# A change to a kernel

A Trainium2 kernel in raw Bass. Each change is traced through the code before it is run; then its result is given, and at the end why.

## The inputs

From the reference program:

~~~python
kernel_name = 'mk_prb_d1_jaxref_r4_11a083'
~~~

The reference program's inputs, by name, type and shape:

~~~text
L0_attn_x: float32 [16, 1024, 256]
L0_attn_Wk: float32 [256, 256]
L0_attn_bk: float32 [256]
L0_attn_Wv: float32 [256, 256]
L0_attn_bv: float32 [256]
L0_attn_Wq: float32 [256, 256]
L0_attn_bq: float32 [256]
L0_attn_Wkp: float32 [256, 256]
L0_attn_bkp: float32 [256]
L0_attn_Wqp: float32 [256, 256]
L0_attn_bqp: float32 [256]
L0_attn_phase_scale: float32 [256]
L0_attn_ln_g: float32 [256]
L0_attn_ln_b: float32 [256]
L0_attn_Wo: float32 [256, 256]
L0_attn_bo: float32 [256]
L0_ffn_Wr: float32 [8, 256]
L0_ffn_Wqkv: float32 [8, 256, 384]
L0_ffn_Wo: float32 [8, 128, 256]
~~~

## The kernel

This version passes the check below. Parts that the changes do not touch are left out, as marked.

~~~python
from contextlib import ExitStack
import numpy as np
import concourse.bass as bass
import concourse.mybir as mybir
F32 = mybir.dt.float32
F32R = mybir.dt.float32r
BF16 = mybir.dt.bfloat16
I32 = mybir.dt.int32
I16 = mybir.dt.int16
U32 = mybir.dt.uint32
ALU = mybir.AluOpType
ACT = mybir.ActivationFunctionType
AX = mybir.AxisListType
P = 128
NB, SEQ, D = 16, 1024, 256
NTOK = NB * SEQ
CH = 64
FC = D // P
HALF = 512
TPH = HALF // P
TPB = SEQ // P
UNITS = NB * (SEQ // HALF) * FC
PAIRS = UNITS - 4
HALVES = UNITS // 2
E, HP, ROT = 8, 128, 64
RH = ROT // 2
K = SEQ // 8
GROW = D + 3 * RH
QW = 3 * HP + 1
EPS = 1e-5
TWO_PI = float(2 * np.pi)
ROUND = float(1.5 * 2 ** 23)
MASKED = -1e30
SCALE = float(HP) ** -0.5
EXPERT_UNITS = NB * E
def build(nc, x, Wk, bk, Wv, bv, Wq, bq, Wkp, bkp, Wqp, bqp, phase_scale, ln_g, ln_b, Wo, bo, Wr, Wqkv, Wfo,
          rope, out):
    with ExitStack() as ctx:
        def sb(name, shape, dt=F32):
            return ctx.enter_context(nc.sbuf_tensor(name, shape, dt))
        def sem(name):
            return ctx.enter_context(nc.semaphore(name))
        xn_rows = nc.dram_tensor("xn_rows", [NTOK, GROW], F32, kind="Internal").ap()
        logit_rows = nc.dram_tensor("logit_rows", [2, NB, E, SEQ], F32, kind="Internal").ap()
        ident = sb("ident", [P, P])
# ... lines 46 to 59 left out
        w_split = sb("w_split", [P, 3, 2, 2, D], F32R)
# ... lines 61 to 67 left out
        wr_t = sb("wr_t", [P, 2, E])
# ... lines 69 to 73 left out
        row_area = sb("row_area", [P, max(2 * TPB * GROW, E * 2 * QW)])
        xn_sb = row_area[:, 0:2 * TPB * GROW].rearrange("p (s t w) -> p s t w", s=2, t=TPB)
        w_qkv = row_area[:, 0:E * 2 * QW].rearrange("p (e h j) -> p e h j", e=E, h=2)
        base_sb = sb("base_sb", [P, 2, TPB, D])
        xn_hi = sb("xn_hi", [P, 2, FC, HALF], F32R)
        xn_lo = sb("xn_lo", [P, 2, FC, HALF], F32R)
        bn = sb("bn", [P, 2, 2, 6])
        mv = sb("mv", [P, 2, 2, 2])
        ve = sb("ve", [P, 2, 2])
# ... lines 83 to 107 left out
        row_ids = sb("row_ids", [P, EXPERT_UNITS], I32)
        w_fo = x_sb[:, 0].rearrange("p t d -> p (t d)").rearrange("p (e d) -> p e d", e=E)
        trig_flat = trig[:, :, :, :, :].rearrange("p s c n t -> p (s c n t)")
        tanh_flat = tanhs[:, :, :, :].rearrange("p s n t -> p (s n t)")
        xg = trig_flat[:, 0:4 * GROW].rearrange("p (s w) -> p s w", s=4)
        xp = trig_flat[:, 4 * GROW:4 * GROW + 4 * D].rearrange("p (s w) -> p s w", s=4)
        xg_t = trig_flat[:, 3072:3584].rearrange("p (s c k) -> p s c k", s=2, c=2)
        qkv = retr_sq[:, :, :, :].rearrange("p s c t -> p (s c t)")[:, 0:4 * QW].rearrange("p (s w) -> p s w", s=4)
        qk_t = tanh_flat[:, 512:1024].rearrange("p (s n w) -> p s n w", s=2, n=2)
        probs = tanh_flat[:, 1024:1280].rearrange("p (s w) -> p s w", s=2)
        probs_t = tanh_flat[:, 1280:1536].rearrange("p (s w) -> p s w", s=2)
        av_t = tanh_flat[:, 1536:1792].rearrange("p (s w) -> p s w", s=2)
        ids_in = sb("ids_in", [P, 4], I32)
        ids_out = sb("ids_out", [P, 4], I32)
        turn_a = sb("turn_a", [P, 2, 2, 2, RH])
        turn_b = sb("turn_b", [P, 2, 2, 2, RH])
        neg_max = sb("neg_max", [P, 2])
        scratch_s = sb("scratch_s", [P, K])
        row_sum = sb("row_sum", [P, 4])
        gate_e = sb("gate_e", [P, 4])
        denom = sb("denom", [P, 1])
        row_scale = sb("row_scale", [P, 2])
        ps = [ctx.enter_context(nc.psum_tensor(f"bank{i}", [P, 512], F32)) for i in range(8)]
        w_in, vec_in, bo_in, wr_in, rope_in, ffn_in, wfo_in = [sem(n) for n in
            ("w_in", "vec_in", "bo_in", "wr_in", "rope_in", "ffn_in", "wfo_in")]
# ... lines 133 to 151 left out
        lg_in, exp_done, gate_step, top_step, ids_mm, ids_done, row_base_set, wr_col_done = [sem(n) for n in (
            "lg_in", "exp_done", "gate_step", "top_step", "ids_mm", "ids_done", "row_base_set",
            "wr_col_done")]
        gathered = [sem(f"gathered{i}") for i in range(4)]
        scattered = [sem(f"scattered{i}") for i in range(4)]
        (ids_in_set, ids_out_set, xg_mm, xgt_done, qkv_mm, turn_done, rope_done, qkv_done,
         gate_done, qkt_mm, qkt_done, score_mm, max_done, prob_done, probt_mm, probt_done, av_mm,
         av_done, xp_mm, denom_done, scale_done, xp_done) = [sem(n) for n in (
            "ids_in_set", "ids_out_set", "xg_mm", "xgt_done", "qkv_mm", "turn_done", "rope_done",
            "qkv_done", "gate_done", "qkt_mm", "qkt_done", "score_mm", "max_done", "prob_done",
            "probt_mm", "probt_done", "av_mm", "av_done", "xp_mm", "denom_done", "scale_done", "xp_done")]
        block = ctx.enter_context(nc.Block())
        def wait(eng, s, count):
            if not isinstance(count, int) or count > 0:
                eng.wait_ge(s, count)
        def settle(eng, passed):
            eng.sem_inc(passed, 1)
        def run_steps(eng, step, begin=-4):
            for s in range(begin, 8):
                step(s // 8, s % 8, s)
            with eng.Fori(1, UNITS // 8 - 1) as k:
                for m in range(8):
                    step(k, m, None)
            for s in range(UNITS - 8, UNITS + 7):
                step(s // 8, s % 8, s)
        def has(s, lo, hi):
            return s is None or lo <= s < hi
        def run_expert_steps(eng, step):
            for i in range(-3, 4):
                step(i // 4, i % 4, i)
            with eng.Fori(1, EXPERT_UNITS // 4 - 1) as k:
                for m in range(4):
                    step(k, m, None)
            for i in range(EXPERT_UNITS - 4, EXPERT_UNITS + 3):
                step(i // 4, i % 4, i)
        x_tiles = x.rearrange("b (t p) d -> b p t d", p=P)
        out_tiles = out.rearrange("b (t p) d -> b p t d", p=P)
        out_rows = out.rearrange("b t d -> (b t) d")
        xn_tiles = xn_rows.rearrange("(b t p) d -> b p t d", b=NB, p=P)
        @block.sync
        def _(sp):
            def load_x(b, slot, i):
                sp.dma_start(x_sb[:, slot, 2 * i:2 * i + 2], x_tiles[b][:, 2 * i:2 * i + 2]
                             ).then_inc(x_in[slot][i], 16)
            for n, w in enumerate((Wk, Wq, Wkp, Wqp, Wv, Wo)):
                sp.dma_start(w_nat[:, n], w.rearrange("(a p) d -> p a d", p=P)).then_inc(w_in, 16)
            for n, v in enumerate((bk, bq, bkp, bqp, bv, phase_scale, ln_g, ln_b)):
                sp.dma_start(vec_rows[2 * n:2 * n + 2, :], v.rearrange("(a p) -> a p", p=P)).then_inc(vec_in, 16)
            sp.dma_start(bo_row[:, :], bo.rearrange("(a n) -> a n", a=1)).then_inc(bo_in, 16)
            sp.dma_start(wr_nat[:, :], Wr).then_inc(wr_in, 16)
            for i in range(TPB // 2):
                load_x(0, 0, i)
            for slot in range(2):
                sp.dma_start(xn_sb[:, slot, :, D:GROW], rope.rearrange("(t p) d -> p t d", p=P)
                             ).then_inc(rope_in, 16)
            for i in range(TPB // 2):
                load_x(1, 1, i)
            def step(k, m, s):
                b = 2 * k + m // 4
                slot = (m // 4) % 2
                if s == UNITS:
                    for half in range(2):
                        sp.wait_ge(lg_out[half], 32 * NB)
                    sp.wait_ge(trig_done, 2 * UNITS)
                    for part, place in enumerate((lg, gate)):
                        sp.dma_start(place, logit_rows[part].rearrange("b e t -> (b e) t")).then_inc(lg_in, 16)
                if m % 4 == 1 and has(s, 0, UNITS):
                    sp.wait_ge(xn_done, 8 * b + 8)
                    if s is not None and s < 4:
                        sp.wait_ge(rope_in, 32)
                    sp.dma_start(xn_tiles[b], xn_sb[:, slot]).then_inc(xn_out[slot], 16)
                if m % 2 == 1 and has(s, 1, UNITS):
                    half = m // 2 % 2
                    sp.wait_ge(lg_copied, 4 * k + m // 2 + 1)
                    for part in range(2):
                        sp.dma_start(logit_rows[part, b][:, half * HALF:(half + 1) * HALF],
                                     lg_sb[part * E:(part + 1) * E, half, :]).then_inc(lg_out[half], 16)
                if has(s, 2, UNITS - 6):
                    xb = 2 * k + (m - 2) // 4
                    sp.wait_ge(base1_done, 8 * k + m - 1)
                    load_x(xb + 2, ((m - 2) // 4) % 2, (m - 2) % 4)
                if m % 2 == 0 and has(s, 8, UNITS + 7):
                    h_b, j = 2 * k + (m - 8) // 4, ((m - 8) // 2) % 2
                    sp.wait_ge(final_done, 4 * (4 * k + (m - 8) // 2) + 4)
                    sp.dma_start(out_tiles[h_b][:, TPH * j:TPH * j + TPH, :],
                                 base_sb[:, ((m - 8) // 4) % 2, TPH * j:TPH * j + TPH, :]).then_inc(out_out[j], 16)
            run_steps(sp, step)
            sp.wait_ge(base_done, UNITS)
            sp.dma_start(w_fo, Wfo.rearrange("e j d -> j e d")).then_inc(wfo_in, 16)
            for j in range(2):
                sp.wait_ge(xn_out[j], 16 * NB // 2)
            for e in range(E):
                sp.dma_start(w_qkv[:, e, :, 0:3 * HP], Wqkv[e].rearrange("(h p) j -> p h j", p=P)
                             ).then_inc(ffn_in, 16)
            for j in range(2):
                sp.wait_ge(out_out[j], 16 * NB)
        @block.tensor
        def _(pe):
# ... lines 250 to 287 left out
            K_BANK, Q_BANK, TP_BANK, LG_BANK = ps[0], ps[1], ps[4], ps[5]
            def step(k, m, s):
                u = 8 * k + m
                b = 2 * k + m // 4
                j, f = (m // 2) % 2, m % 2
                slot = (m // 4) % 2
                if has(s, 0, UNITS):
                    wait(pe, lo_done, u - m % 2 + 2)
                    for n, bank, ready in ((0, K_BANK, k_mm), (1, Q_BANK, q_mm), (2, ps[2 + m % 2], v_mm)):
                        if n < 2:
                            wait(pe, tanh_done, 2 * u - 1 + n)
                        else:
                            wait(pe, bound_done, u - 1)
                        for g, (wp, part) in enumerate(((0, xn_lo), (1, xn_hi), (0, xn_hi))):
                            for c in range(2):
                                mm = pe.matmul(bank[:, :], w_split[:, n, c, wp, f * P:(f + 1) * P],
                                               part[:, j, c, :], start=(g + c == 0), stop=(g + c == 3))
                        mm.then_inc(ready, 1)
                    if m % 2 == 0:
                        wait(pe, lg_copied, 4 * k + m // 2)
                    for c in range(2):
                        mm = pe.matmul(LG_BANK[0:2 * E, :], wr_split[:, c, :, :].rearrange("p h e -> p (h e)"),
                                       (xn_lo, xn_hi)[m % 2][:, j, c, :], start=(m % 2 + c == 0),
                                       stop=(m % 2 + c == 2))
                    if m % 2 == 1:
                        mm.then_inc(lg_mm, 1)
                if has(s, -3, PAIRS + 1):
                    q, mq = u - 1, (m - 1) % 8
                    wait(pe, xn_done, 2 * q + 10)
                    wait(pe, hi_done, q + 4)
                    for t in range(2):
                        for c in range(2):
                            mm = pe.transpose(TP_BANK[:, c * D + t * P:c * D + (t + 1) * P],
                                              xn_sb[:, (mq // 4 + 1) % 2, 2 * (mq % 4) + t, c * P:(c + 1) * P],
                                              ident[:, :])
                    mm.then_inc(tp_mm, 1)
                first = m % 2 == 0
                if has(s, 4, UNITS + 4):
                    h, mh = 4 * k + (m - (4 if first else 5)) // 2, ((m - (4 if first else 5)) // 2) % 2
                    wait(pe, square_done, 2 * h + 2)
                    for t in range(0, 2) if first else range(2, 4):
                        bank = ps[6 + t % 2]
                        wait(pe, proj_done, 4 * h + t - 1)
                        for c in range(2):
                            pe.matmul(bank[:, 0:D + 1], retr[:, mh, c, t * P:(t + 1) * P], wo_c[:, c, :],
                                      start=(c == 0), stop=(c == 1))
                        for c in range(2):
                            mm = pe.matmul(bank[:, D + 1:D + 2], retr_sq[:, mh, c, t * P:(t + 1) * P],
                                           ones[:, 0:1], start=(c == 0), stop=(c == 1))
                        mm.then_inc(proj_mm, 1)
            run_steps(pe, step)
            pe.wait_ge(top_step, 64)
            pe.wait_ge(proj_done, 4 * HALVES)
            pe.transpose(ps[0][:, 0:P], picked[:, :], ident[:, :]).then_inc(ids_mm, 1)
            pe.wait_ge(ids_done, 1)
            pe.wait_ge(wfo_in, 16)
            pe.wait_ge(ffn_in, 16 * E)
            pe.wait_ge(wr_col_done, 1)
            def expert_step(k, m, i):
                n = 4 * k + m
                if has(i, 0, EXPERT_UNITS):
                    wait(pe, xgt_done, n + 1)
                    for c in range(2):
                        mm = pe.matmul(ps[1][:, 0:QW], xg_t[:, m % 2, c, :], w_qkv[:, k // 4, c, :],
                                       start=(c == 0), stop=(c == 1))
                    mm.then_inc(qkv_mm, 1)
                if has(i, 1, EXPERT_UNITS + 1):
                    wait(pe, rope_done, n)
                    for t in range(2):
                        mm = pe.transpose(ps[2][:, t * K:(t + 1) * K], qkv[:, (m - 1) % 4, t * HP:(t + 1) * HP],
                                          ident[:, :])
                    mm.then_inc(qkt_mm, 1)
                if has(i, 2, EXPERT_UNITS + 2):
                    wait(pe, prob_done, n - 1)
                    pe.transpose(ps[4][:, 0:K], probs[:, m % 2, :], ident[:, :]).then_inc(probt_mm, 1)
                if has(i, -1, EXPERT_UNITS - 1):
                    g = (m + 1) % 4
                    pe.wait_ge(gathered[g], 16 * (k + (m + 1) // 4) + 16)
                    for c in range(2):
                        mm = pe.transpose(ps[0][:, c * P:(c + 1) * P], xg[:, g, c * P:(c + 1) * P], ident[:, :])
                    mm.then_inc(xg_mm, 1)
                if has(i, 3, EXPERT_UNITS + 3):
                    wait(pe, av_done, n - 2)
                    if i is not None and i > EXPERT_UNITS:
                        wait(pe, xp_done, n - 4)
                    pe.matmul(ps[6 + (m - 3) % 2][:, 0:D], av_t[:, (m - 3) % 2, :],
                              w_fo[:, (k + (m - 3) // 4) // 4, :], start=True, stop=True).then_inc(xp_mm, 1)
                if has(i, 1, EXPERT_UNITS + 1):
                    u = (m - 1) % 2
                    wait(pe, qkt_done, n)
                    pe.matmul(ps[3][:, 0:K], qk_t[:, u, 0, :], qk_t[:, u, 1, :], start=True, stop=False)
                    pe.matmul(ps[3][:, 0:K], ident_bf[:, :], causal[:, :], start=False, stop=True
                              ).then_inc(score_mm, 1)
                if has(i, 2, EXPERT_UNITS + 2):
                    wait(pe, probt_done, n - 1)
                    pe.matmul(ps[5][:, 0:K], qkv[:, (m - 2) % 4, 2 * HP:3 * HP], probs_t[:, m % 2, :],
                              start=True, stop=True).then_inc(av_mm, 1)
            run_expert_steps(pe, expert_step)
        @block.scalar
        def _(act):
            nc.scalar.preload_act_table_set("silu_and_others")
# ... lines 389 to 398 left out
            for n in range(2):
                act.wait_ge(fold_mm, n + 1)
                nc.scalar.activation(w_split[:, n, :, 0, :], ps[n][:, :].rearrange("p (c d) -> p c d", c=2),
                                     ACT.Copy).then_inc(w_hi_done, 1)
            def step(k, m, s):
                u = 8 * k + m
                b = 2 * k + m // 4
                f, slot = m % 2, (m // 4) % 2
                q, mq = u - 1, (m - 1) % 8
                if s == UNITS + 2:
                    nc.scalar.preload_act_table_set("exp_and_others")
                    act.wait_ge(gate_step, 1)
                    nc.scalar.activation(gate, lg, ACT.Exp, scale=-1.0).then_inc(exp_done, 1)
                if has(s, -3, PAIRS + 1):
                    qslot = (mq // 4 + 1) % 2
# ... lines 414 to 444 left out
                if has(s, 4, UNITS + 4):
                    h, mh = 4 * k + (m - (4 if first else 5)) // 2, ((m - (4 if first else 5)) // 2) % 2
                    wait(act, final_done, 4 * h - (6 if first else 4))
                    for t in range(0, 2) if first else range(2, 4):
                        wait(act, proj_mm, 4 * h + t + 1)
                        nc.scalar.activation(proj[:, mh, t, :], ps[6 + t % 2][:, 0:D + 2], ACT.Copy
                                             ).then_inc(proj_done, 1)
                if m % 2 == 1 and has(s, 1, UNITS):
                    wait(act, lg_mm, 4 * k + m // 2 + 1)
                    wait(act, lg_out[m // 2 % 2], 32 * b)
                    nc.scalar.activation(lg_sb[:, m // 2 % 2, :], ps[5][0:2 * E, :], ACT.Copy
                                         ).then_inc(lg_copied, 1)
                if has(s, -3, PAIRS + 1):
                    wait(act, tp_mm, q + 5)
                    wait(act, lo_done, q + 3)
                    both = ps[4][:, :].rearrange("p (c d) -> p c d", c=2)
                    nc.scalar.activation(xn_stage[:, mq % 2], both, ACT.Copy).then_inc(stage_done, 1)
                    nc.scalar.activation(xn_hi[:, mq // 2 % 2, :, mq % 2 * D:(mq % 2 + 1) * D], both, ACT.Copy
                                         ).then_inc(hi_done, 1)
            run_steps(act, step)
            def expert_step(k, m, i):
                n = 4 * k + m
                if has(i, 0, EXPERT_UNITS):
                    wait(act, qkv_mm, n + 1)
                    nc.scalar.activation(qkv[:, m, :], ps[1][:, 0:QW], ACT.Copy).then_inc(qkv_done, 1)
                if has(i, 2, EXPERT_UNITS + 2):
                    wait(act, probt_mm, n - 1)
                    nc.scalar.activation(probs_t[:, m % 2, :], ps[4][:, 0:K], ACT.Copy).then_inc(probt_done, 1)
                if has(i, -1, EXPERT_UNITS - 1):
                    wait(act, xg_mm, n + 2)
                    nc.scalar.activation(xg_t[:, (m + 1) % 2], ps[0][:, 0:D].rearrange("p (c k) -> p c k", c=2),
                                         ACT.Copy).then_inc(xgt_done, 1)
                if has(i, 1, EXPERT_UNITS + 1):
                    mp = (m - 1) % 4
                    wait(act, max_done, n)
                    nc.scalar.activation(probs[:, mp % 2, :], ps[3][:, 0:K], ACT.Exp, scale=SCALE,
                                         bias=neg_max[:, mp % 2:mp % 2 + 1], accum_out=row_sum[:, mp:mp + 1]
                                         ).then_inc(prob_done, 1)
                    wait(act, qkv_done, n)
                    nc.scalar.activation(gate_e[:, mp:mp + 1], qkv[:, mp, 3 * HP:QW], ACT.Exp, scale=-1.0
                                         ).then_inc(gate_done, 1)
                if has(i, 2, EXPERT_UNITS + 2):
                    wait(act, av_mm, n - 1)
                    nc.scalar.activation(av_t[:, m % 2, :], ps[5][:, 0:K], ACT.Copy).then_inc(av_done, 1)
            act.wait_ge(ids_done, 1)
            run_expert_steps(act, expert_step)
        @block.vector
        def _(dve):
# ... lines 493 to 501 left out
            BN0 = 2
            def step(k, m, s):
                u = 8 * k + m
                f = m % 2
# ... lines 506 to 521 left out
                def final(t):
                    mf = m - (7 if first else 8)
                    mh = (mf // 2) % 2
                    row = base_sb[:, (mf // 4) % 2, TPH * mh + t, :]
                    nc.vector.scalar_tensor_tensor(out=row, in0=proj[:, mh, t, 0:D],
                                                   scalar=rstd2[:, mh, t:t + 1], in1=row,
                                                   op0=ALU.mult, op1=ALU.add).then_inc(final_done, 1)
# ... lines 529 to 602 left out
            def as_f32(ap):
                return ap.bitcast(F32)
# ... lines 605 to 628 left out
            steps = 0
            def top_rounds(values, replaced_by, keep):
                nonlocal steps
                for r in range(K // 8):
                    eight = picked[:, 8 * r:8 * r + 8] if keep else top8[:, r % 2, :]
                    nc.vector.max(eight, values).then_inc(top_step, 1)
                    steps += 1
                    dve.wait_ge(top_step, steps)
                    nc.vector.match_replace(values, eight, values, replaced_by).then_inc(top_step, 1)
                    steps += 1
                    dve.wait_ge(top_step, steps)
# ... lines 640 to 646 left out
            top_rounds(rank_key, 0.0, True)
            for j in range(2):
                dve.wait_ge(xn_out[j], 16 * NB // 2)
            nc.vector.tensor_copy(w_qkv[:, :, :, 3 * HP:QW].rearrange("p e c o -> p e (c o)"),
                                  wr_t[:, :, :].rearrange("p c e -> p e c")).then_inc(wr_col_done, 1)
            dve.wait_ge(ids_mm, 1)
            by_expert = "p (e b) -> p e b"
            nc.vector.tensor_tensor(row_ids[:, :].rearrange(by_expert, e=E),
                                    row_base[:, :].rearrange(by_expert, e=E),
                                    ps[0][:, 0:P].rearrange("p (b e) -> p e b", e=E), ALU.subtract
                                    ).then_inc(ids_done, 1)
            def expert_step(k, m, i):
                n = 4 * k + m
                if has(i, 1, EXPERT_UNITS + 1):
                    wait(dve, qkt_mm, n)
                    nc.vector.tensor_copy(qk_t[:, (m - 1) % 2], ps[2][:, 0:2 * K].rearrange("p (t k) -> p t k", t=2)
                                          ).then_inc(qkt_done, 1)
                if has(i, 0, EXPERT_UNITS):
                    heads = qkv[:, m, 0:2 * HP]
                    rotated = heads.rearrange("p (t h r) -> p t h r", t=2, r=RH)[:, :, 0:2, :]
                    row = xg[:, m, :]
                    cos = row[:, D:D + RH].unsqueeze(1).unsqueeze(1).to_broadcast([P, 2, 2, RH])
                    wait(dve, qkv_done, n + 1)
                    nc.vector.tensor_tensor(turn_a[:, m % 2], rotated, cos, ALU.mult).then_inc(turn_done, 1)
                    for h in range(2):
                        sin = row[:, D + (1 + h) * RH:D + (2 + h) * RH].unsqueeze(1).to_broadcast([P, 2, RH])
                        nc.vector.tensor_tensor(turn_b[:, m % 2, :, h, :], rotated[:, :, 1 - h, :], sin, ALU.mult
                                                ).then_inc(turn_done, 1)
                    dve.wait_ge(turn_done, 3 * n + 3)
                    nc.vector.tensor_tensor(
                        heads.rearrange("p (t j) -> p t j", t=2)[:, :, 0:ROT], turn_a[:, m % 2].rearrange("p t h r -> p t (h r)"),
                        turn_b[:, m % 2].rearrange("p t h r -> p t (h r)"), ALU.add).then_inc(rope_done, 1)
                if has(i, 1, EXPERT_UNITS + 1):
                    u = (m - 1) % 2
                    wait(dve, score_mm, n)
                    nc.vector.tensor_scalar(scratch_s[:, :], ps[3][:, 0:K], -SCALE, None, ALU.mult, ALU.min,
                                            accum_out=neg_max[:, u:u + 1]).then_inc(max_done, 1)
                if has(i, 3, EXPERT_UNITS + 3):
                    u = (m - 3) % 4
                    wait(dve, gate_done, n - 2)
                    nc.vector.scalar_tensor_tensor(out=denom[:, :], in0=gate_e[:, u:u + 1], scalar=1.0,
                                                   in1=row_sum[:, u:u + 1], op0=ALU.add, op1=ALU.mult
                                                   ).then_inc(denom_done, 1)
                    wait(dve, denom_done, n - 2)
                    nc.vector.reciprocal(row_scale[:, u % 2:u % 2 + 1], denom[:, :]).then_inc(scale_done, 1)
                    wait(dve, scattered[u], 16 * (k + (m - 3) // 4))
                    wait(dve, xp_mm, n - 2)
                    wait(dve, scale_done, n - 2)
                    nc.vector.tensor_scalar(xp[:, u, :], ps[6 + u % 2][:, 0:D], row_scale[:, u % 2:u % 2 + 1], None,
                                            ALU.mult).then_inc(xp_done, 1)
            run_expert_steps(dve, expert_step)
        @block.gpsimd
        def _(pool):
            nc.gpsimd.memset(ident[:, :], 0.0).then_inc(pool_set, 1)
            nc.gpsimd.memset(causal[:, :], 0.0).then_inc(pool_set, 1)
            pool.wait_ge(pool_set, 2)
            nc.gpsimd.affine_select(out=ident[:, :], in_=ident[:, :], compare_op=ALU.not_equal, fill=1.0, base=0,
# ... lines 704 to 706 left out
            pool.wait_ge(pool_set, 4)
            nc.gpsimd.tensor_copy(ident_bf[:, :], ident[:, :]).then_inc(pool_set, 1)
            nc.gpsimd.iota(row_base[:, :], pattern=[[0, E], [SEQ, NB]], base=SEQ, channel_multiplier=0
                           ).then_inc(row_base_set, 1)
            pool.wait_ge(bn_done, 2)
            def step(k, m, s):
                u = 8 * k + m
                if has(s, -2, PAIRS + 2):
                    mq = (m - 2) % 8
                    wait(pool, hi_done, u + 3)
                    place = (slice(None), mq // 2 % 2, slice(None), slice(mq % 2 * D, (mq % 2 + 1) * D))
                    nc.gpsimd.tensor_tensor(xn_lo[place], xn_stage[:, mq % 2], xn_hi[place].bitcast(F32),
                                            ALU.subtract).then_inc(lo_done, 1)
                if has(s, -4, PAIRS):
                    wait(pool, mv_done, 2 * u + 10)
                    wait(pool, xn_done, 2 * u + 6)
                    settle(pool, pool_passed)
                    nc.gpsimd.tensor_scalar(ve[:, m % 2, :], mv[:, m % 2, :, 1], EPS, None, ALU.add).then_inc(ve_done, 1)
                    nc.gpsimd.tensor_scalar(neg_mean[:, m % 2, :], mv[:, m % 2, :, 0], -1.0, None, ALU.mult
                                            ).then_inc(ve_done, 1)
                    pool.wait_ge(ve_done, 2 * u + 10)
                    nc.gpsimd.tensor_tensor(rstd[:, m % 2, :], ve[:, m % 2, :], power[:, 0:2], ALU.pow
                                            ).then_inc(rstd_done, 1)
                    pool.wait_ge(rstd_done, u + 5)
                    nc.gpsimd.tensor_tensor(shift[:, m % 2, :], neg_mean[:, m % 2, :], rstd[:, m % 2, :], ALU.mult
                                            ).then_inc(shift_done, 1)
                if has(s, 2, UNITS + 2):
                    b, slot, i = 2 * k + (m - 2) // 4, ((m - 2) // 4) % 2, (m - 2) % 4
                    if i == 0:
                        wait(pool, xn_done, 8 * b + 8)
                    if i % 2 == 0:
                        wait(pool, out_out[i // 2], 16 * (b - 1))
                    tiles = base_sb[:, slot, 2 * i:2 * i + 2]
                    nc.gpsimd.tensor_tensor(tiles, x_sb[:, slot, 2 * i:2 * i + 2],
                                            xn_sb[:, slot, 2 * i:2 * i + 2, 0:D], ALU.add).then_inc(base1_done, 1)
                    wait(pool, base1_done, u - 1)
                    if s == 2:
                        pool.wait_ge(fold_done, 3)
                    nc.gpsimd.tensor_tensor(tiles, tiles, const_row[:, :].unsqueeze(1).to_broadcast([P, 2, D]),
                                            ALU.add).then_inc(base_done, 1)
                if has(s, 1, UNITS + 1):
                    wait(pool, turned_done, u)
                    wait(pool, proj_mm, 4 * (4 * k + (m - 1) // 2) - 4)
                    nc.gpsimd.tensor_tensor(retr[:, (m - 1) // 2 % 2, (m - 1) % 2, :], turned[(m - 1) % 2][:, 0, :],
                                            turned[(m - 1) % 2][:, 1, :], ALU.add).then_inc(retr_done, 1)
                if m % 2 == 0 and has(s, 6, UNITS + 5):
                    h, mh = 4 * k + (m - 6) // 2, ((m - 6) // 2) % 2
                    wait(pool, var2e_done, h + 1)
                    wait(pool, final_done, 4 * h - 4)
                    nc.gpsimd.tensor_tensor(rstd2[:, mh, :], var2e[:, mh, :], power[:, 0:TPH], ALU.pow
                                            ).then_inc(rstd2_done, 1)
            run_steps(pool, step)
            for j in range(2):
                pool.wait_ge(out_out[j], 16 * NB)
                pool.wait_ge(xn_out[j], 16 * NB // 2)
            nc.gpsimd.iota(back_i, pattern=[[-1, SEQ]], base=SEQ, channel_multiplier=0).then_inc(row_base_set, 1)
            pool.wait_ge(ids_done, 1)
            def expert_step(k, m, i):
                n = 4 * k + m
                if has(i, -3, EXPERT_UNITS - 3):
                    g = (m + 3) % 4
                    kg = k + (m + 3) // 4
                    wait(pool, gathered[g], 16 * kg)
                    wait(pool, rope_done, n)
                    wait(pool, xg_mm, n)
                    nc.gpsimd.tensor_copy(ids_in[:, g:g + 1], row_ids[:, bass.ds(n + 3, 1)]
                                          ).then_inc(ids_in_set, 1)
                    pool.wait_ge(ids_in_set, n + 4)
                    settle(pool, pool_passed)
                    nc.gpsimd.indirect_dma_start(
                        out=xg[:, g, :], out_offset=None, in_=xn_rows,
                        in_offset=bass.IndirectOffsetOnAxis(ap=ids_in[:, g:g + 1].bitcast(U32), axis=0)
                    ).then_inc(gathered[g], 16)
                if has(i, 3, EXPERT_UNITS + 3):
                    g = (m - 3) % 4
                    ks = k + (m - 3) // 4
                    wait(pool, scattered[g], 16 * ks)
                    nc.gpsimd.tensor_copy(ids_out[:, g:g + 1], row_ids[:, bass.ds(n - 3, 1)]
                                          ).then_inc(ids_out_set, 1)
                    pool.wait_ge(ids_out_set, n - 2)
                    wait(pool, xp_done, n - 2)
                    settle(pool, pool_passed)
                    nc.gpsimd.indirect_dma_start(
                        out=out_rows, out_offset=bass.IndirectOffsetOnAxis(ap=ids_out[:, g:g + 1].bitcast(U32),
                                                                           axis=0),
                        in_=xp[:, g, :], in_offset=None, compute_op=ALU.add).then_inc(scattered[g], 16)
            run_expert_steps(pool, expert_step)
            for g in range(4):
                pool.wait_ge(scattered[g], 16 * EXPERT_UNITS // 4)
def rope_rows():
    inv_freq = (1.0 / np.float32(10000.0) ** (np.arange(RH, dtype=np.float32) * np.float32(2.0) / np.float32(ROT))
                ).astype(np.float32)
    angle = np.arange(SEQ, dtype=np.float32)[:, None] * inv_freq
    cos, sin = np.cos(angle), np.sin(angle)
    return np.ascontiguousarray(np.concatenate([cos, -sin, sin], axis=1).astype(np.float32))
_INS = ["L0_attn_x", "L0_attn_Wk", "L0_attn_bk", "L0_attn_Wv", "L0_attn_bv", "L0_attn_Wq", "L0_attn_bq",
        "L0_attn_Wkp", "L0_attn_bkp", "L0_attn_Wqp", "L0_attn_bqp", "L0_attn_phase_scale", "L0_attn_ln_g",
        "L0_attn_ln_b", "L0_attn_Wo", "L0_attn_bo", "L0_ffn_Wr", "L0_ffn_Wqkv", "L0_ffn_Wo"]
def kernel(**inputs):
# ... lines 806 to 809 left out
    for name in _INS:
        a = np.ascontiguousarray(inputs[name])
        arrays[f"in_{name}"] = a
        args.append(nc.dram_tensor(f"in_{name}", a.shape, mybir.dt.from_np(a.dtype), kind="ExternalInput").ap())
    arrays["rope_rows"] = rope_rows()
    args.append(nc.dram_tensor("rope_rows", [SEQ, 3 * RH], F32, kind="ExternalInput").ap())
    args.append(nc.dram_tensor("out_x", [NB, SEQ, D], F32, kind="ExternalOutput").ap())
# ... lines 817 to 820 left out
~~~

## The check

Each version is built for the chip and then run in the instruction-level simulator with its race detector on. The run must end, and the outputs must be finite and agree with the reference within bounds. A version can fail by a data race, a semaphore race, a deadlock, NaN or inf, wrong values, a read of memory that it has not written, or a refusal by the build. The simulator fills memory that was never written with NaN and refuses most reads of bytes that still belong to an earlier tile.

## Change 1, to the kernel above

~~~diff
--- before.py
+++ after.py
@@ -26,7 +26,7 @@
 RH = ROT // 2
 K = SEQ // 8
 GROW = D + 3 * RH
-QW = 3 * HP + 1
+QW = 3 * HP + 2
 EPS = 1e-5
 TWO_PI = float(2 * np.pi)
 ROUND = float(1.5 * 2 ** 23)
@@ -74,9 +74,12 @@
         row_area = sb("row_area", [P, max(2 * TPB * GROW, E * 2 * QW)])
         xn_sb = row_area[:, 0:2 * TPB * GROW].rearrange("p (s t w) -> p s t w", s=2, t=TPB)
         w_qkv = row_area[:, 0:E * 2 * QW].rearrange("p (e h j) -> p e h j", e=E, h=2)
+        w_rows = row_area[:, 0:E * 2 * QW].rearrange("p (r j) -> p r j", r=E * 2)
         base_sb = sb("base_sb", [P, 2, TPB, D])
-        xn_hi = sb("xn_hi", [P, 2, FC, HALF], F32R)
-        xn_lo = sb("xn_lo", [P, 2, FC, HALF], F32R)
+        xn_split = sb("xn_split", [P, 2 * 2 * FC * HALF], F32R)
+        xn_hi, xn_lo = [xn_split[:, n * 2 * FC * HALF:(n + 1) * 2 * FC * HALF].rearrange(
+            "p (s c t) -> p s c t", s=2, c=FC) for n in range(2)]
+        w_cur = xn_split[:, 0:4 * 2 * QW].rearrange("p (r h j) -> p r h j", r=4, h=2)
         bn = sb("bn", [P, 2, 2, 6])
         mv = sb("mv", [P, 2, 2, 2])
         ve = sb("ve", [P, 2, 2])
@@ -109,16 +112,17 @@
         w_fo = x_sb[:, 0].rearrange("p t d -> p (t d)").rearrange("p (e d) -> p e d", e=E)
         trig_flat = trig[:, :, :, :, :].rearrange("p s c n t -> p (s c n t)")
         tanh_flat = tanhs[:, :, :, :].rearrange("p s n t -> p (s n t)")
-        xg = trig_flat[:, 0:4 * GROW].rearrange("p (s w) -> p s w", s=4)
-        xp = trig_flat[:, 4 * GROW:4 * GROW + 4 * D].rearrange("p (s w) -> p s w", s=4)
-        xg_t = trig_flat[:, 3072:3584].rearrange("p (s c k) -> p s c k", s=2, c=2)
+        xg = trig_flat[:, 0:8 * GROW].rearrange("p (s w) -> p s w", s=8)
+        xp = trig_flat[:, 8 * GROW:8 * GROW + 4 * D].rearrange("p (s w) -> p s w", s=4)
+        xg_split = w_split[:, 0, :, :, :].rearrange("p c h d -> p (c h d)").rearrange(
+            "p (s h w) -> p s h w", s=2, h=2)
         qkv = retr_sq[:, :, :, :].rearrange("p s c t -> p (s c t)")[:, 0:4 * QW].rearrange("p (s w) -> p s w", s=4)
         qk_t = tanh_flat[:, 512:1024].rearrange("p (s n w) -> p s n w", s=2, n=2)
         probs = tanh_flat[:, 1024:1280].rearrange("p (s w) -> p s w", s=2)
         probs_t = tanh_flat[:, 1280:1536].rearrange("p (s w) -> p s w", s=2)
         av_t = tanh_flat[:, 1536:1792].rearrange("p (s w) -> p s w", s=2)
-        ids_in = sb("ids_in", [P, 4], I32)
-        ids_out = sb("ids_out", [P, 4], I32)
+        ids_in = sb("ids_in", [P, 8], I32)
+        ids_out = sb("ids_out", [P, 8], I32)
         turn_a = sb("turn_a", [P, 2, 2, 2, RH])
         turn_b = sb("turn_b", [P, 2, 2, 2, RH])
         neg_max = sb("neg_max", [P, 2])
@@ -152,12 +156,12 @@
         lg_in, exp_done, gate_step, top_step, ids_mm, ids_done, row_base_set, wr_col_done = [sem(n) for n in (
             "lg_in", "exp_done", "gate_step", "top_step", "ids_mm", "ids_done", "row_base_set",
             "wr_col_done")]
-        gathered = [sem(f"gathered{i}") for i in range(4)]
+        gathered = [sem(f"gathered{i}") for i in range(8)]
         scattered = [sem(f"scattered{i}") for i in range(4)]
-        (ids_in_set, ids_out_set, xg_mm, xgt_done, qkv_mm, turn_done, rope_done, qkv_done,
+        (ids_in_set, ids_out_set, xg_mm, xg_hi_done, xg_lo_done, wx_hi_done, wx_lo_done, qkv_mm, turn_done, rope_done, qkv_done,
          gate_done, qkt_mm, qkt_done, score_mm, max_done, prob_done, probt_mm, probt_done, av_mm,
          av_done, xp_mm, denom_done, scale_done, xp_done) = [sem(n) for n in (
-            "ids_in_set", "ids_out_set", "xg_mm", "xgt_done", "qkv_mm", "turn_done", "rope_done",
+            "ids_in_set", "ids_out_set", "xg_mm", "xg_hi_done", "xg_lo_done", "wx_hi_done", "wx_lo_done", "qkv_mm", "turn_done", "rope_done",
             "qkv_done", "gate_done", "qkt_mm", "qkt_done", "score_mm", "max_done", "prob_done",
             "probt_mm", "probt_done", "av_mm", "av_done", "xp_mm", "denom_done", "scale_done", "xp_done")]
         block = ctx.enter_context(nc.Block())
@@ -177,13 +181,13 @@
         def has(s, lo, hi):
             return s is None or lo <= s < hi
         def run_expert_steps(eng, step):
-            for i in range(-3, 4):
-                step(i // 4, i % 4, i)
-            with eng.Fori(1, EXPERT_UNITS // 4 - 1) as k:
-                for m in range(4):
+            for i in range(-5, 8):
+                step(i // 8, i % 8, i)
+            with eng.Fori(1, EXPERT_UNITS // 8 - 2) as k:
+                for m in range(8):
                     step(k, m, None)
-            for i in range(EXPERT_UNITS - 4, EXPERT_UNITS + 3):
-                step(i // 4, i % 4, i)
+            for i in range(EXPERT_UNITS - 16, EXPERT_UNITS + 3):
+                step(i // 8, i % 8, i)
         x_tiles = x.rearrange("b (t p) d -> b p t d", p=P)
         out_tiles = out.rearrange("b (t p) d -> b p t d", p=P)
         out_rows = out.rearrange("b t d -> (b t) d")
@@ -341,15 +345,17 @@
             pe.transpose(ps[0][:, 0:P], picked[:, :], ident[:, :]).then_inc(ids_mm, 1)
             pe.wait_ge(ids_done, 1)
             pe.wait_ge(wfo_in, 16)
-            pe.wait_ge(ffn_in, 16 * E)
-            pe.wait_ge(wr_col_done, 1)
             def expert_step(k, m, i):
-                n = 4 * k + m
+                n = 8 * k + m
                 if has(i, 0, EXPERT_UNITS):
-                    wait(pe, xgt_done, n + 1)
-                    for c in range(2):
-                        mm = pe.matmul(ps[1][:, 0:QW], xg_t[:, m % 2, c, :], w_qkv[:, k // 4, c, :],
-                                       start=(c == 0), stop=(c == 1))
+                    if m == 0:
+                        wait(pe, wx_lo_done, k + 2 if i is None else min(k + 2, 2 * E))
+                    wait(pe, xg_lo_done, n + 1)
+                    row = k // 2 % 2 * 2
+                    for g, (xpart, wp) in enumerate(((1, 0), (0, 1), (0, 0))):
+                        for c in range(2):
+                            mm = pe.matmul(ps[1][:, 0:QW], xg_split[:, m % 2, xpart, c * P:(c + 1) * P],
+                                           w_cur[:, row + c, wp, :], start=(g + c == 0), stop=(g + c == 3))
                     mm.then_inc(qkv_mm, 1)
                 if has(i, 1, EXPERT_UNITS + 1):
                     wait(pe, rope_done, n)
@@ -360,18 +366,12 @@
                 if has(i, 2, EXPERT_UNITS + 2):
                     wait(pe, prob_done, n - 1)
                     pe.transpose(ps[4][:, 0:K], probs[:, m % 2, :], ident[:, :]).then_inc(probt_mm, 1)
-                if has(i, -1, EXPERT_UNITS - 1):
-                    g = (m + 1) % 4
-                    pe.wait_ge(gathered[g], 16 * (k + (m + 1) // 4) + 16)
-                    for c in range(2):
-                        mm = pe.transpose(ps[0][:, c * P:(c + 1) * P], xg[:, g, c * P:(c + 1) * P], ident[:, :])
-                    mm.then_inc(xg_mm, 1)
                 if has(i, 3, EXPERT_UNITS + 3):
                     wait(pe, av_done, n - 2)
                     if i is not None and i > EXPERT_UNITS:
                         wait(pe, xp_done, n - 4)
                     pe.matmul(ps[6 + (m - 3) % 2][:, 0:D], av_t[:, (m - 3) % 2, :],
-                              w_fo[:, (k + (m - 3) // 4) // 4, :], start=True, stop=True).then_inc(xp_mm, 1)
+                              w_fo[:, (k + (m - 3) // 8) // 2, :], start=True, stop=True).then_inc(xp_mm, 1)
                 if has(i, 1, EXPERT_UNITS + 1):
                     u = (m - 1) % 2
                     wait(pe, qkt_done, n)
@@ -382,6 +382,13 @@
                     wait(pe, probt_done, n - 1)
                     pe.matmul(ps[5][:, 0:K], qkv[:, (m - 2) % 4, 2 * HP:3 * HP], probs_t[:, m % 2, :],
                               start=True, stop=True).then_inc(av_mm, 1)
+                if has(i, -2, EXPERT_UNITS - 2):
+                    g = (m + 2) % 8
+                    wait(pe, xg_lo_done, n + 2)
+                    pe.wait_ge(gathered[g], 16 * (k + (m + 2) // 8) + 16)
+                    for c in range(2):
+                        mm = pe.transpose(ps[0][:, c * P:(c + 1) * P], xg[:, g, c * P:(c + 1) * P], ident[:, :])
+                    mm.then_inc(xg_mm, 1)
             run_expert_steps(pe, expert_step)
         @block.scalar
         def _(act):
@@ -463,17 +470,13 @@
                                          ).then_inc(hi_done, 1)
             run_steps(act, step)
             def expert_step(k, m, i):
-                n = 4 * k + m
+                n = 8 * k + m
                 if has(i, 0, EXPERT_UNITS):
                     wait(act, qkv_mm, n + 1)
-                    nc.scalar.activation(qkv[:, m, :], ps[1][:, 0:QW], ACT.Copy).then_inc(qkv_done, 1)
+                    nc.scalar.activation(qkv[:, m % 4, :], ps[1][:, 0:QW], ACT.Copy).then_inc(qkv_done, 1)
                 if has(i, 2, EXPERT_UNITS + 2):
                     wait(act, probt_mm, n - 1)
                     nc.scalar.activation(probs_t[:, m % 2, :], ps[4][:, 0:K], ACT.Copy).then_inc(probt_done, 1)
-                if has(i, -1, EXPERT_UNITS - 1):
-                    wait(act, xg_mm, n + 2)
-                    nc.scalar.activation(xg_t[:, (m + 1) % 2], ps[0][:, 0:D].rearrange("p (c k) -> p c k", c=2),
-                                         ACT.Copy).then_inc(xgt_done, 1)
                 if has(i, 1, EXPERT_UNITS + 1):
                     mp = (m - 1) % 4
                     wait(act, max_done, n)
@@ -481,11 +484,25 @@
                                          bias=neg_max[:, mp % 2:mp % 2 + 1], accum_out=row_sum[:, mp:mp + 1]
                                          ).then_inc(prob_done, 1)
                     wait(act, qkv_done, n)
-                    nc.scalar.activation(gate_e[:, mp:mp + 1], qkv[:, mp, 3 * HP:QW], ACT.Exp, scale=-1.0
+                    nc.scalar.activation(gate_e[:, mp:mp + 1], qkv[:, mp, 3 * HP:3 * HP + 1], ACT.Exp, scale=-1.0
                                          ).then_inc(gate_done, 1)
                 if has(i, 2, EXPERT_UNITS + 2):
                     wait(act, av_mm, n - 1)
                     nc.scalar.activation(av_t[:, m % 2, :], ps[5][:, 0:K], ACT.Copy).then_inc(av_done, 1)
+                if has(i, -2, EXPERT_UNITS - 2):
+                    wait(act, xg_mm, n + 3)
+                    nc.scalar.activation(xg_split[:, m % 2, 0, :], ps[0][:, 0:D], ACT.Copy).then_inc(xg_hi_done, 1)
+                if m == 1 and has(i, 0, EXPERT_UNITS - 16):
+                    split_hi(k + 2)
+            def split_hi(r):
+                nc.scalar.activation(w_cur[:, r % 4, 0, :], w_rows[:, r, :], ACT.Copy
+                                     ).then_inc(wx_hi_done, 1)
+            act.wait_ge(ffn_in, 16 * E)
+            act.wait_ge(wr_col_done, 2)
+            act.wait_ge(v_mm, UNITS)
+            act.wait_ge(lg_mm, 2 * NB)
+            split_hi(0)
+            split_hi(1)
             act.wait_ge(ids_done, 1)
             run_expert_steps(act, expert_step)
         @block.vector
@@ -647,8 +664,18 @@
             top_rounds(rank_key, 0.0, True)
             for j in range(2):
                 dve.wait_ge(xn_out[j], 16 * NB // 2)
-            nc.vector.tensor_copy(w_qkv[:, :, :, 3 * HP:QW].rearrange("p e c o -> p e (c o)"),
-                                  wr_t[:, :, :].rearrange("p c e -> p e c")).then_inc(wr_col_done, 1)
+            for half in range(2):
+                nc.vector.tensor_copy(w_qkv[:, :, :, 3 * HP + half:3 * HP + half + 1].rearrange("p e c o -> p e (c o)"),
+                                      wr_t[:, :, :].rearrange("p c e -> p e c")).then_inc(wr_col_done, 1)
+            def split_lo(r):
+                wait(dve, wx_hi_done, r + 1)
+                here = r % 4
+                nc.vector.tensor_tensor(w_cur[:, here, 1, :], w_rows[:, r, :], w_cur[:, here, 0, :].bitcast(F32),
+                                        ALU.subtract).then_inc(wx_lo_done, 1)
+            dve.wait_ge(ffn_in, 16 * E)
+            dve.wait_ge(wr_col_done, 2)
+            split_lo(0)
+            split_lo(1)
             dve.wait_ge(ids_mm, 1)
             by_expert = "p (e b) -> p e b"
             nc.vector.tensor_tensor(row_ids[:, :].rearrange(by_expert, e=E),
@@ -656,13 +683,13 @@
                                     ps[0][:, 0:P].rearrange("p (b e) -> p e b", e=E), ALU.subtract
                                     ).then_inc(ids_done, 1)
             def expert_step(k, m, i):
-                n = 4 * k + m
+                n = 8 * k + m
                 if has(i, 1, EXPERT_UNITS + 1):
                     wait(dve, qkt_mm, n)
                     nc.vector.tensor_copy(qk_t[:, (m - 1) % 2], ps[2][:, 0:2 * K].rearrange("p (t k) -> p t k", t=2)
                                           ).then_inc(qkt_done, 1)
                 if has(i, 0, EXPERT_UNITS):
-                    heads = qkv[:, m, 0:2 * HP]
+                    heads = qkv[:, m % 4, 0:2 * HP]
                     rotated = heads.rearrange("p (t h r) -> p t h r", t=2, r=RH)[:, :, 0:2, :]
                     row = xg[:, m, :]
                     cos = row[:, D:D + RH].unsqueeze(1).unsqueeze(1).to_broadcast([P, 2, 2, RH])
@@ -672,6 +699,14 @@
                         sin = row[:, D + (1 + h) * RH:D + (2 + h) * RH].unsqueeze(1).to_broadcast([P, 2, RH])
                         nc.vector.tensor_tensor(turn_b[:, m % 2, :, h, :], rotated[:, :, 1 - h, :], sin, ALU.mult
                                                 ).then_inc(turn_done, 1)
+                if has(i, -1, EXPERT_UNITS - 1):
+                    wait(dve, xg_hi_done, n + 2)
+                    here = xg_split[:, (m + 1) % 2]
+                    nc.vector.tensor_tensor(here[:, 1, :], ps[0][:, 0:D], here[:, 0, :].bitcast(F32), ALU.subtract
+                                            ).then_inc(xg_lo_done, 1)
+                if m == 3 and has(i, 0, EXPERT_UNITS - 16):
+                    split_lo(k + 2)
+                if has(i, 0, EXPERT_UNITS):
                     dve.wait_ge(turn_done, 3 * n + 3)
                     nc.vector.tensor_tensor(
                         heads.rearrange("p (t j) -> p t j", t=2)[:, :, 0:ROT], turn_a[:, m % 2].rearrange("p t h r -> p t (h r)"),
@@ -689,7 +724,7 @@
                                                    ).then_inc(denom_done, 1)
                     wait(dve, denom_done, n - 2)
                     nc.vector.reciprocal(row_scale[:, u % 2:u % 2 + 1], denom[:, :]).then_inc(scale_done, 1)
-                    wait(dve, scattered[u], 16 * (k + (m - 3) // 4))
+                    wait(dve, scattered[u], 16 * (2 * k + (m - 3) // 4))
                     wait(dve, xp_mm, n - 2)
                     wait(dve, scale_done, n - 2)
                     nc.vector.tensor_scalar(xp[:, u, :], ps[6 + u % 2][:, 0:D], row_scale[:, u % 2:u % 2 + 1], None,
@@ -762,32 +797,34 @@
             nc.gpsimd.iota(back_i, pattern=[[-1, SEQ]], base=SEQ, channel_multiplier=0).then_inc(row_base_set, 1)
             pool.wait_ge(ids_done, 1)
             def expert_step(k, m, i):
-                n = 4 * k + m
-                if has(i, -3, EXPERT_UNITS - 3):
-                    g = (m + 3) % 4
-                    kg = k + (m + 3) // 4
-                    wait(pool, gathered[g], 16 * kg)
-                    wait(pool, rope_done, n)
-                    wait(pool, xg_mm, n)
-                    nc.gpsimd.tensor_copy(ids_in[:, g:g + 1], row_ids[:, bass.ds(n + 3, 1)]
-                                          ).then_inc(ids_in_set, 1)
-                    pool.wait_ge(ids_in_set, n + 4)
+                n = 8 * k + m
+                if has(i, -5, EXPERT_UNITS - 5):
+                    g = (m + 5) % 8
+                    if m % 4 == 0 or i == -5:
+                        count = 4 - m % 4 if i is None else min(4 - m % 4, EXPERT_UNITS - 5 - i)
+                        wait(pool, xg_mm, n + 1)
+                        nc.gpsimd.tensor_copy(ids_in[:, m:m + count], row_ids[:, bass.ds(n + 5, count)]
+                                              ).then_inc(ids_in_set, 1)
+                        pool.wait_ge(ids_in_set, 2 * k + m // 4 + 3)
+                    wait(pool, rope_done, n - 2)
                     settle(pool, pool_passed)
                     nc.gpsimd.indirect_dma_start(
                         out=xg[:, g, :], out_offset=None, in_=xn_rows,
-                        in_offset=bass.IndirectOffsetOnAxis(ap=ids_in[:, g:g + 1].bitcast(U32), axis=0)
+                        in_offset=bass.IndirectOffsetOnAxis(ap=ids_in[:, m:m + 1].bitcast(U32), axis=0)
                     ).then_inc(gathered[g], 16)
                 if has(i, 3, EXPERT_UNITS + 3):
                     g = (m - 3) % 4
-                    ks = k + (m - 3) // 4
+                    ks = 2 * k + (m - 3) // 4
                     wait(pool, scattered[g], 16 * ks)
-                    nc.gpsimd.tensor_copy(ids_out[:, g:g + 1], row_ids[:, bass.ds(n - 3, 1)]
-                                          ).then_inc(ids_out_set, 1)
-                    pool.wait_ge(ids_out_set, n - 2)
+                    if m % 4 == 0 or i == 3:
+                        count = 4 - m % 4 if i is None else min(4 - m % 4, EXPERT_UNITS + 3 - i)
+                        nc.gpsimd.tensor_copy(ids_out[:, m:m + count], row_ids[:, bass.ds(n - 3, count)]
+                                              ).then_inc(ids_out_set, 1)
+                        pool.wait_ge(ids_out_set, 2 * k + m // 4 + 1)
                     wait(pool, xp_done, n - 2)
                     settle(pool, pool_passed)
                     nc.gpsimd.indirect_dma_start(
-                        out=out_rows, out_offset=bass.IndirectOffsetOnAxis(ap=ids_out[:, g:g + 1].bitcast(U32),
+                        out=out_rows, out_offset=bass.IndirectOffsetOnAxis(ap=ids_out[:, m:m + 1].bitcast(U32),
                                                                            axis=0),
                         in_=xp[:, g, :], in_offset=None, compute_op=ALU.add).then_inc(scattered[g], 16)
             run_expert_steps(pool, expert_step)
~~~

### Trace

1. Hunks in order.
 - QW becomes 386, so row_area, qkv and w_qkv strides change.
 - w_rows is a new view of row_area. xn_hi and xn_lo become views of xn_split, and w_cur overlays its start.
 - xg gets 8 slots; xp moves to 2816 in trig_flat; xg_split overlays w_split[:, 0]; ids_in and ids_out get 8 columns.
 - gathered gets 8 semaphores; xgt_done gives way to xg_hi_done, xg_lo_done, wx_hi_done and wx_lo_done.
 - run_expert_steps uses period 8, starting at -5.
 - PE: three split products in bank 1; transposes into bank 0 move to lead 2 and to the end of the step.
 - ACT: xg hi copy and split_hi. DVE: two wr columns, xg lo, split_lo.
 - Pool: batched index copies, gather lead 5, rescaled scatter counts.

2. Sizes. w_rows needs 16*386 = 6176 elements, which is the max against 2*8*352 = 5632; the growth is 64 bytes per partition, so no space sum is needed. w_cur is 4*2*386 = 3088 of 4096 elements. xg is 8*352 = 2816 and xp ends at 3840. The declaration of trig is left out; the old xg_t reached 3584. With t = 512 and pairs in s and c, the next natural size is 4096, which covers 3840. qkv takes 4*386 = 1544, against 1540 before. A bank holds 512 fp32, so 386 fits.

3. Loop coverage. range(-5, 8) covers i to 7, Fori(1, 14) covers k = 1..13, that is 8..111, and range(112, 131) finishes. This abuts as the old loop did: 31*4 = 124. Every i is visited once.

4. Weight columns: is column 385 unwritten? `for half in range(2)` writes columns 384 and 385 from wr_t, each raising wr_col_done. ACT and DVE both wait for 2 and for `ffn_in, 16 * E`, so all 386 columns have a writer before split_hi(0). The gate reads only `3 * HP:3 * HP + 1`.

5. Does w_cur overwrite xn_hi or xn_lo while PE still reads them? ACT waits `v_mm, UNITS` = 64 and `lg_mm, 2 * NB` = 32. lg_mm rises on odd m, 32 times, and its last rise follows the last read of xn_lo and xn_hi; the Trainium skill's TensorE page has matmuls complete in program order. The same v_mm wait covers K-weight reads in w_split[:, 0], now xg_split. DVE writes there only after wx_hi_done or xg_hi_done. Do lg, gate or rank_key live in xn_split? Those declarations are left out, and no printed line places them there.

6. Ring of weight rows. Expert e needs rows 2e and 2e+1 during k = 2e and 2e+1; `row = k // 2 % 2 * 2` equals (2e)%4. The wait at m = 0: k=0 needs 2, produced before the loop; k=1 needs 3, from split_lo(2) at k=0, m=3; k=14 needs 16, from row 15 at k=13; k=15 is capped at 16. Overwrite: at step k, m=1, ACT writes slot (k+2)%4, which held row k-2. For k=2, row 0 was last used by unit 15; ACT has already waited qkv_mm for unit 17. For k=3, row 1 was also last used at unit 15. Both are safe. The has bound 112 stops at k=13.

7. Operand split. hi is an ACT copy to F32R; lo is `w_rows - hi` and `ps[0] - hi` on DVE, with one PSUM input at most. Products are lo*hi, hi*lo and hi*hi, start at g+c=0 and stop at g+c=3 (g=2, c=1). That is one group in bank 1. LG_BANK is not touched in this phase.

8. xg_split and bank 0. ACT writes unit i+2 in slot m%2 after its own wait `qkv_mm, n + 1` in the same step, so unit i has been read. At i=-2, m=6, slot 0 takes unit 0. DVE at step -1 writes lo into (7+1)%2 = 0. PE at step 0 waits xg_lo_done 1. PE refills bank 0 with unit i+2 after xg_lo_done i+2, meaning unit i+1 has been read by ACT (DVE waited on xg_hi_done) and DVE. ACT and DVE reads of the bank are therefore serial. The first transpose follows ids_done, after DVE reads ps[0] for row_ids.

9. The removed xgt_done also freed bank 1. Is that order lost? PE for unit i waits xg_lo_done i+1, raised in DVE step i-1 after DVE's `wait(dve, qkv_done, n + 1)` for unit i-1. Hence ACT's copy of bank 1 has finished. Other banks: bank 3 closes by `prob_done, n - 1`, bank 5 by `av_done, n - 2`, bank 2 by rope_done, which follows the earlier qk_t copy on DVE. Banks 6/7 at unit i-3 need xp(i-5), done in DVE step i-2 before rope(i-1); the tail has the explicit xp_done wait.

10. Gather slots. Unit n+5 lands where unit n-3 was. `rope_done, n - 2` covers units to n-3, hence cos and sin reads. PE's read: at m%4 = 0 Pool waits xg_mm n0+1, covering units to n0, and n-3 <= n0 for the next three steps. xg_mm itself follows PE's wait on gathered, so the old gather has landed and its increments are ordered. PE's count `16 * (k + (m + 2) // 8) + 16`: i=-2 gives 16 for slot 0; i=6 gives 32. Right.

11. ids_in. Copies at i=-5 (column 3, unit 0), -4 (columns 4..7, units 1..4), 0, 4, 8; the wait value 2k+m//4+3 gives 1, 2, 3, 4, 5. At i=4 columns 4..7 are rewritten; their readers are gathers of units 1..4, and xg_mm 5 proves them landed. The last batch at i=120 has count min(4, 3) = 3, units 125..127.

12. ids_out. First copy i=3, column 3, wait 1; i=4 wait 2; i=8 wait 3; i=128 count 3, wait 33. Previous readers at step n are units n-11..n-8; Pool has waited scattered for n-11..n-7 in steps n-4..n. ks = 2k+(m-3)//4 equals (n-3)//4, as does DVE's xp wait. Scatter-adds to one batch are 16 units apart, and each group of slots is waited on at a lag of 4, so no accumulate overlaps another on the same rows.

13. Deadlock. PE step i start needs xg_lo(i), DVE step i-1, which needs xg_hi(i), ACT step i-2, which needs PE's transpose at the end of step i-2. That transpose needs xg_lo(i-1) from DVE step i-2, whose earlier waits are PE (b) and ACT's qkv copy in step i-2; both precede PE's transpose. PE's score waits on qk_t, first in the DVE step. Gather for that transpose is Pool step i-5. split_lo at m=3 waits split_hi at m=1. At i=-2 and -1 the waits that go negative are skipped. No cycle closes.

14. w_fo index (k+(m-3)//8)//2: unit 16 at k=2, m=3 gives 1; unit 15 at k=2, m=2 gives (2-1)//2 = 0. Right. Register expressions with % in AP indices are new on printed lines; the Trainium skill does not say whether they lower, and nothing printed opposes them.

15. Weighing. No fault was found. The riskiest new access is w_cur over xn_split, written before ids_done; it is closed by `act.wait_ge(lg_mm, 2 * NB)`. The forecast is a pass, with remaining doubt in left-out aliases and index expressions.

Verdict before the run: it passes the check (chance of passing: 79 in 100).

### Result

The version passed the check.

## Why change 1 passed

A near version deadlocked:

~~~text
DeadlockException: Deadlock detected!
simulate(): machine quiescent with 26 timeline(s) still parked — deadlock:
  core 0 I-2189: parked on SemWait { wait: SyncWait { sync_type: semaphore, id: 193, ant_name: Some("wx_lo_done"), wait_mode: sem_ge_imm, wait_value: Some(17), wait_reg: None }, receive_overhead_ns: 12 }
  core 0 I-3537: parked on SemWait { wait: SyncWait { sync_type: semaphore, id: 194, ant_name: Some("qkv_mm"), wait_mode: sem_ge_imm, wait_value: Some(121), wait_reg: None }, receive_overhead_ns: 8 }
[cut]
~~~

From that version to this one:

~~~diff
--- before.py
+++ after.py
@@ -350,5 +350,5 @@
                 if has(i, 0, EXPERT_UNITS):
                     if m == 0:
-                        wait(pe, wx_lo_done, k + 2)
+                        wait(pe, wx_lo_done, k + 2 if i is None else min(k + 2, 2 * E))
                     wait(pe, xg_lo_done, n + 1)
                     row = k // 2 % 2 * 2
~~~

The place that could most easily break is the weight-row wait that PE makes once every eight units: `wait(pe, wx_lo_done, k + 2 if i is None else min(k + 2, 2 * E))`.

The supply of `wx_lo_done` is finite. `split_lo(0)` and `split_lo(1)` run before the loop, and `split_lo(k + 2)` runs at m = 3 only under `has(i, 0, EXPERT_UNITS - 16)`. That is k = 0 to 13, rows 2 to 15, so 16 increments, equal to `2 * E`.

The demand at m = 0 is k + 2: 2 at k = 0, 15 at k = 13 and 16 at k = 14. At k = 15 it would be 17.

The near version's message shows that wait: `wx_lo_done`, `wait_value: Some(17)`. The second parked wait, `qkv_mm` at 121, is n + 1 for n = 120, the first unit of k = 15; it is likely ACT's `wait(act, qkv_mm, n + 1)`, starved by PE.

The cap makes 17 into 16. It loses no ordering, because k = 15 uses rows 14 and 15, both split by count 16. In the Fori, k ends at 13, so the uncapped value there is at most 15. By the code, a wait may not exceed the total increments.

The trace in hindsight. The forecast was right. Step 6 decided it: "k=15 is capped at 16", together with "The has bound 112 stops at k=13", accounts for exactly the 16 increments and the final wait. One sentence is false: step 7 ends with "LG_BANK is not touched in this phase", but `LG_BANK` is `ps[5]`, which the `av_mm` matmul of the expert phase writes, as step 9's "bank 5" shows. The slip does no harm, because that matmul waits on `probt_done`, which ACT raises after its last router copy from `ps[5]`, and the change leaves these lines as they were.

Step 2 rested on the left-out size of `trig`, step 5 on the left-out places of `lg`, `gate` and `rank_key`, and step 14 left open whether `k // 2 % 2 * 2` and `r % 4` lower as indices. The pass settles for the build and simulator that these caused no failure. No chip run is given.

To carry over. When a producer runs ahead of its consumer and stops early at the tail, total its increments and compare them with the consumer's wait value on the last trip, not only on the first and middle ones.
